# A change to a kernel

A Trainium2 kernel in raw Bass. Each change is traced through the code before it is run; then its result is given, and at the end why.

## The inputs

The reference program's inputs, by name, type and shape:

~~~text
L0_attn_x: float32 [4, 1024, 128]
L0_attn_wq: float32 [128, 32]
L0_attn_bq: float32 [32]
L0_attn_wqc: float32 [32, 0]
L0_attn_bqc: float32 [0]
L0_attn_wqr: float32 [128, 128]
L0_attn_bqr: float32 [128]
L0_attn_wkv: float32 [128, 32]
L0_attn_bkv: float32 [32]
L0_attn_wkr: float32 [128, 128]
L0_attn_bkr: float32 [128]
L0_attn_wkc: float32 [32, 0]
L0_attn_bkc: float32 [0]
L0_attn_wv: float32 [32, 128]
L0_attn_bv: float32 [128]
L0_attn_wo: float32 [128, 128]
L0_attn_bo: float32 [128]
L0_ffn_ln_scale: float32 [128]
L0_ffn_ln_bias: float32 [128]
L0_ffn_gate_w: float32 [8, 128]
L0_ffn_Wg: float32 [8, 128, 256]
L0_ffn_Wu: float32 [8, 128, 256]
L0_ffn_Wd: float32 [8, 256, 128]
L0_ffn_sWg: float32 [128, 256]
L0_ffn_sWu: float32 [128, 256]
L0_ffn_sWd: float32 [256, 128]
~~~

## The kernel

This version passes the check below. Parts that the changes do not touch are left out, as marked.

~~~python
from contextlib import ExitStack
import numpy as np
import concourse.bass as bass
from concourse import mybir
F32 = mybir.dt.float32
F32R = mybir.dt.float32r
BF16 = mybir.dt.bfloat16
I32 = mybir.dt.int32
ALU = mybir.AluOpType
ACT = mybir.ActivationFunctionType
AX_X = mybir.AxisListType.X
P = 128
B, S, E = 4, 1024, 128
H, HD = 16, 8
# ... lines 15 to 19 left out
CT = 512
NT = CT // P
CHUNKS = B * S // CT
PAIRS = CHUNKS // 2
GH = 4
NG = H // GH
G = B * NG
QT = S // P
VW = HD + 1
ROWS = 9 * HD
MROWS = ROWS + 3
KROWS = 96
PAIR_OF_ONES = float(np.array([0x3F803F80], np.uint32).view(np.float32)[0])
DMA = 16
# ... lines 34 to 47 left out
def wait(eng, sem, value):
    if value > 0:
        eng.wait_ge(sem, value)
STEPS = [
# ... lines 52 to 62 left out
NS = len(STEPS)
HALF0 = 3
PTN = 4
LAG = 2
# ... lines 67 to 98 stand in the diff
FULL_AT = (G - 2, 34)
EARLY_TILES = 24
# ... lines 101 to 106 left out
UNITS = [(q, 0, PAIR_T) for q in range(PAIRS)]
def chunks_of(u):
    q, lo, hi = UNITS[u]
# ... lines 110 to 127 left out
        for slot, items in enumerate(wide_items(g)):
# ... lines 129 to 135 left out
WIDE = wide_order()
def used_after(kind, g, which):
    return next(n + 1 for _, _, k, gg, w, n in WIDE if (k, gg, w) == (kind, g, which))
def block_kernel(nc, x_d, wq_d, wqs_d, bq_d, wk_d, wks_d, bk_d, wkv_d, bkv_d, wv_d, bv_d, wo_d, bo_d,
# ... lines 140 to 142 left out
    vd = nc.dram_tensor("v_ones", (B, P, QT, H * VW), F32, kind="Internal").ap()
# ... lines 144 to 150 left out
    with ExitStack() as top:
        ps = top.enter_context(nc.psum_tensor("ps", [P, 8, CT], F32))
        psw = ps[:, :, :].rearrange("p b n -> p (b n)")
        def sb(stack, name, shape, dt=F32):
            return stack.enter_context(nc.sbuf_tensor(name, shape, dt))
        def sem(stack, name):
            return stack.enter_context(nc.semaphore(name))
# ... lines 158 to 166 left out
        identb = sb(top, "identb", [P, P], BF16)
        neghalf = sb(top, "neghalf", [P, NT])
        RING = 3
# ... lines 170 to 175 stand in the diff
        mask = sb(top, "mask", [P, S])
        unread = x1[:].rearrange("p h t e -> p h (t e)").bitcast(BF16)
# ... lines 178 to 200 stand in the diff
        def fill_rows(sp, a, r, lo, hi, value):
            return sp.dma_start(a[lo:hi, r].rearrange("p h s -> p (h s)").bitcast(F32), const_d[value].partition_broadcast(hi - lo))
        def scores_for_max(pe, odd, g, which):
            hh, tiles = MAX_ITEMS[which]
            for qi, col in tiles:
                width = P * (qi + 1)
# ... lines 207 to 213 stand in the diff
            hh, tiles = MAX_ITEMS[which]
            wait(dve, wide_used, n - 1)
            for qi, col in tiles:
                width = P * (qi + 1)
                last = nc.vector.tensor_tensor_reduce(
                    out=unread[:, odd, col:col + width], in0=psw[:, 2 * CT * odd + col:2 * CT * odd + col + width],
# ... lines 220 to 225 stand in the diff
            last.then_inc(steps, 1)
            dve.wait_ge(steps, base + 1)
# ... lines 228 to 230 left out
            dve.wait_ge(steps, base + 2)
            nc.vector.tensor_scalar_add(ve, mv[:, :, 1], EPS).then_inc(steps, 1)
        with ExitStack() as one:
# ... lines 234 to 275 left out
            v_ready = sem(one, "v_ready")
            v_ok = sem(one, "v_ok")
            stored = [sem(one, f"stored{p}") for p in range(2)]
            NSTORE = 7
            GROUP0_AT = CHUNKS - 4
            FILL_AT = [1, 2, 3]
# ... lines 282 to 286 left out
            def _(sp):
# ... lines 288 to 292 left out
                def store(j, p):
                    c = 2 * j + p
                    at = slice(p * CT, (p + 1) * CT)
                    sp.wait_ge(v_ok, c + 1)
                    qb, kb, vb = qd[j], kd[j], vd[j]
                    sp.dma_start(vb[:, NT * p:NT * p + NT, :], v_st[:, p]).then_inc(stored[p], DMA)
                    sp.wait_ge(low_ok, 2 * c + 2)
                    for i in range(3):
# ... lines 301 to 319 stand in the diff
            def _(pool):
                nc.gpsimd.memset(neghalf[:], -0.5)
                nc.gpsimd.memset(identf[:], 0.0)
                nc.gpsimd.memset(identb[:], 0.0)
                nc.gpsimd.memset(v_st[:], 1.0).then_inc(ones_ok, 1)
                pool.wait_ge(ones_ok, 1)
                for m in (identf, identb):
                    last = nc.gpsimd.affine_select(out=m[:], in_=m[:], compare_op=ALU.not_equal, fill=1.0, base=0,
                                                   pattern=[[-1, P]], channel_multiplier=1)
                last.then_inc(ident_ok, 1)
                nc.gpsimd.memset(mask[:], 0.0).then_inc(mask_ok, 1)
                pool.wait_ge(mask_ok, 1)
                nc.gpsimd.affine_select(out=mask[:, S - P:], in_=mask[:, S - P:], compare_op=ALU.is_ge, fill=NEG, base=0,
                                        pattern=[[-1, P]], channel_multiplier=1).then_inc(mask_ok, 1)
# ... lines 334 to 359 left out
                for j in range(PAIRS):
                    pair(j)
# ... lines 362 to 367 stand in the diff
                                 (w_qs[:], wqs_d), (w_k[:], wk_d), (w_ks[:], wks_d), (cols[:, 2:4], bk_d),
                                 (w_v[0:DC, :], wv_d), (w_v[DC:DC + 1, :], bv_d)):
                    act.dma_start(dst, src).then_inc(w_in, DMA)
                def keep_xT(c, p):
                    act.wait_ge(xT_ready, c + 1)
                    wait(act, proj, 5 * (c - 1))
                    act.activation(xnT[:, p], ps[:, B_XT], ACT.Copy).then_inc(xT_ok, 1)
# ... lines 375 to 389 left out
                def part_mid(c, p, i):
                    act.wait_ge(rest_ok, 2 * c + i + 1)
                    act.activation(parts[:, p, i, 1], rest[:, p, i], ACT.Copy).then_inc(mid_ok, 1)
                def pair(j):
                    for p in range(2):
                        c = 2 * j + p
                        act.wait_ge(proj, 5 * c + 1)
                        wait(act, v_ready, c - 1)
# ... lines 398 to 404 left out
                        wait(act, stored[p], DMA * NSTORE * j)
                        for i in range(2):
# ... lines 407 to 411 left out
                            if i == 0:
                                act.wait_ge(v_ready, c + 1)
                                act.activation(v_st[:, p].rearrange("p t (h w) -> p (t h) w", w=VW)[:, :, 0:HD],
                                               ps[:, B_V].rearrange("p (th w) -> p th w", w=HD), ACT.Copy).then_inc(v_ok, 1)
                        if exists(c + 2, CHUNKS):
                            normalize_act(c + 2, p)
                for j in range(PAIRS):
# ... lines 419 to 424 stand in the diff
                    c = 2 * j + p
                    dve.wait_ge(x_ok[p], DMA * (j + 1))
                    ln_stats(dve, ln, 3 * c, x1[:, p], st1[:, p], mv1[:, p], ve1[:, p])
                def normalize(c, p):
                    dve.wait_ge(rstd_ok, c + 1)
                    nc.vector.scalar_tensor_tensor(nb1[:, p], mv1[:, p, :, 0], -1.0, rstd1[:, p], ALU.mult,
                                                   ALU.mult).then_inc(nb_ok, 1)
                    for t in range(BY_DVE):
                        last = nc.vector.tensor_scalar(x1[:, p, t], x1[:, p, t], mv1[:, p, t, 0:1], rstd1[:, p, t:t + 1],
                                                       ALU.subtract, ALU.mult)
# ... lines 435 to 442 left out
                def pair(j):
                    for p in range(2):
# ... lines 445 to 447 left out
                        for i in range(4):
                            dst, table = ((direct[:, p, i // 2], cos), (ps[:, 1 + i], sin))[i % 2]
                            dve.wait_ge(proj, 5 * c + 2 + i)
                            nc.vector.scalar_tensor_tensor(dst, ps[:, 1 + i], cols[:, i:i + 1],
                                                           table[:, at], ALU.add, ALU.mult).then_inc(rope, 1)
                            if i % 2:
                                dve.wait_ge(rope, 4 * c + i + 1)
                                nc.vector.tensor_tensor(direct[:, p, i // 2], direct[:, p, i // 2],
                                                        ps[:, 1 + i], ALU.add).then_inc(added, 1)
# ... lines 457 to 460 left out
                                    normalize(c + 2, p)
                for j in range(PAIRS):
# ... lines 463 to 471 stand in the diff
                    pe.wait_ge(xn_ok, c + 1)
                    pe.wait_ge(xn_act, c + 1)
# ... lines 474 to 481 left out
                def pair(j):
                    for p in range(2):
# ... lines 484 to 500 left out
                        last.then_inc(v_ready, 1)
                for j in range(PAIRS):
                    pair(j)
# ... lines 504 to 512 stand in the diff
        xfT = sb(top, "rows_turned", [P, 2, CT])
        xs = sb(top, "rows", [P, 2, 2, NT, XW])
# ... lines 515 to 606 left out
        def row_scale(pool, u):
            _, lo, hi = UNITS[u]
# ... lines 609 to 634 left out
        def keep_at(act, c, bank):
            act.wait_ge(at_turned, c + 1)
            wait(act, projected, c - 1)
            act.activation(x1T[:, c % 2], ps[:, bank], ACT.Copy).then_inc(at_kept, 1)
        def keep_proj(act, c, bank):
            act.wait_ge(projected, c + 1)
            act.activation(at_of(c).rearrange("p t e -> p (t e)"), ps[:, bank], ACT.Copy).then_inc(proj_kept, 1)
        def keep_xf(act, c, bank):
# ... lines 643 to 645 left out
            act.activation(xfT[:, c % 2], ps[:, bank], ACT.Copy).then_inc(xfT_ok, 1)
        def exps(act, u):
            _, lo, hi = UNITS[u]
            act.wait_ge(rt, RT * u + R1)
            act.activation(ex[:, lo:hi], lg[:, lo:hi], ACT.Exp).then_inc(ex_ok, 1)
        def prepare(dve, part):
# ... lines 652 to 662 left out
            elif part == 4:
                v.tensor_scalar(gate_s[:], gate[:], cols[:, 4:5], None, ALU.mult).then_inc(set_up, 1)
# ... lines 665 to 690 left out
        def shift(dve, k, c):
            dve.wait_ge(rstd_ok[k], c + 1)
            v.scalar_tensor_tensor(nb[:, k, c], mv[:, k, c, :, 0], -1.0, rstd[:, k, c], ALU.mult,
                                   ALU.mult).then_inc(shifted[k], 1)
# ... lines 695 to 702 left out
        def row_var_of(dve, u, part):
            _, lo, hi = UNITS[u]
            of = chunks_of(u)
            a = rr2[:, 0, lo:hi].rearrange("p (c t) -> p c t", t=NT)
            if part == 0:
                dve.wait_ge(rstd_ok[1], of.stop)
                wait(dve, row_root, u)
                v.tensor_tensor(a, rstd[:, 1, of], rstd[:, 1, of], ALU.mult).then_inc(row_var, 1)
            elif part == 1:
                dve.wait_ge(row_var, 3 * u + 1)
                v.tensor_tensor(a, a, mv[:, 1, of, :, 1], ALU.mult).then_inc(row_var, 1)
# ... lines 714 to 721 left out
        def scaled(dve, c, bank):
# ... lines 723 to 725 left out
            v.tensor_tensor(lg[:, i], ps[:, bank, c % 2 * NT * NE:(c % 2 + 1) * NT * NE].rearrange("p (t e) -> p t e", e=NE),
                            rr2[:, 1, i].unsqueeze(2).to_broadcast([P, NT, NE]), ALU.mult).then_inc(lg_ok, 1)
        def route1(dve, u, part):
            _, lo, hi = UNITS[u]
            n, l = RT * u, lg[:, lo:hi]
            if part == 0:
                dve.wait_ge(lg_ok, chunks_of(u).stop)
                v.tensor_tensor(l, l, base_lg[:].unsqueeze(1).to_broadcast([P, hi - lo, NE]), ALU.add).then_inc(rt, 1)
# ... lines 734 to 739 left out
        def route2(dve, u, part):
# ... lines 741 to 747 left out
            elif part == 1:
                dve.wait_ge(rt, n + 2)
                v.tensor_tensor(pr[:, i], ex[:, i], each(sc[:, 1, i]), ALU.mult).then_inc(rt, 1)
                dve.wait_ge(rt, n + 3)
                v.reduce_max(sc[:, 2, i], pr[:, i], AX_X).then_inc(rt, 1)
            elif part == 2:
# ... lines 754 to 756 left out
                v.tensor_tensor(tmp[:, i], tmp[:, i], rank[:, i], ALU.mult).then_inc(rt, 1)
# ... lines 758 to 762 left out
            elif part == 4:
                dve.wait_ge(rt, n + 8)
                v.scalar_tensor_tensor(pr[:, i], oh[:, 0, i], -2.0, pr[:, i], ALU.mult, ALU.add).then_inc(rt, 1)
                dve.wait_ge(rt, n + 9)
                v.reduce_max(sc[:, 4, i], pr[:, i], AX_X).then_inc(rt, 1)
            elif part == 5:
# ... lines 769 to 771 left out
                v.tensor_tensor(tmp[:, i], tmp[:, i], rank[:, i], ALU.mult).then_inc(rt, 1)
# ... lines 773 to 777 left out
            elif part == 7:
                dve.wait_ge(rt, n + 14)
                v.tensor_tensor(oh_b[:, q % 2, i], oh[:, 0, i], oh[:, 1, i], ALU.add).then_inc(rt, 1)
                dve.wait_ge(rt, n + 15)
                v.reduce_sum(sc[:, 6], oh_b[:, q % 2, i].rearrange("p t e -> p e t"), AX_X).then_inc(rt, 1)
            elif part == 8:
                dve.wait_ge(rt, n + 16)
                v.tensor_tensor(seen[:, u + 1], seen[:, u], sc[:, 6], ALU.add).then_inc(rt, 1)
                v.tensor_tensor(sc[:, 7, i], sc[:, 2, i], sc[:, 4, i], ALU.add).then_inc(rt, 1)
# ... lines 787 to 791 left out
            elif part == 10:
# ... lines 793 to 795 left out
                for k in range(2):
                    v.tensor_tensor(xs[:, lo // NT:hi // NT, k, :, COL_W],
                                    sc[:, 2 + 2 * k, i].rearrange("p (c t) -> p c t", t=NT),
                                    sc[:, 7, i].rearrange("p (c t) -> p c t", t=NT), ALU.mult).then_inc(rt, 1)
        R2_PARTS = 11
        def route3(dve, u, bank, at=0):
            _, lo, hi = UNITS[u]
            dve.wait_ge(ranked, u + 1)
            v.tensor_tensor(pr[:, lo:hi], ps[:, bank, at:at + (hi - lo) * NE].rearrange("p (t e) -> p t e", e=NE), region[:, lo:hi],
                            ALU.add).then_inc(rt, 1)
        def places(dve, u):
# ... lines 807 to 809 left out
            v.tensor_tensor(tmp[:, i], oh[:, 0, i], pr[:, i], ALU.mult).then_inc(rt, 1)
            v.tensor_tensor(ex[:, i], oh[:, 1, i], pr[:, i], ALU.mult).then_inc(rt, 1)
# ... lines 812 to 815 left out
        def turn_at(pe, c, bank):
            pe.wait_ge(wide_used, used_after("out", NG * (c // 2 + 1) - 1, c % 2))
# ... lines 818 to 844 left out
        def ranks(pe, u, bank, at=0):
# ... lines 846 to 855 left out
            nc.tensor.matmul(ps[:, bank, at:at + n].rearrange("p (t e) -> p t e", e=NE), ones_b[:],
                             seen[:, u].unsqueeze(1).to_broadcast([P, hi - lo, NE]),
# ... lines 858 to 876 stand in the diff
            TILE_RING = 9
            ring_words = 4 * CT
            q_words, k_words = (a[:].rearrange("p r h s -> p (r h s)").bitcast(F32) for a in (q_space, k_space))
            qw, kw = ([a[:, r * ring_words:(r + 1) * ring_words] for r in range(RING)] for a in (q_words, k_words))
# ... lines 881 to 1000 left out
            def hi(act, c):
# ... lines 1002 to 1008 left out
                act.activation(x_hi[:, c % 2], rows_of(c), ACT.Copy).then_inc(hi_ok, 1)
# ... lines 1010 to 1014 left out
            def get_y(eng, c, k):
                rows = slice(TOKENS * k + CT * c, TOKENS * k + CT * (c + 1))
                eng.dma_start(y_in(c)[:, k], y_d[rows].rearrange("(p t) e -> p t e", p=P)).then_inc(y_got[c], DMA)
# ... lines 1018 to 1020 left out
            def sync_behind(sp):
# ... lines 1022 to 1034 left out
                def tiles_to_row(of, a, n):
                    for dst, i in ((w_at, 0), (row_at, 1)):
                        sp.dma_start(dst[0:1, a:a + n], of[0:n, i:i + 1]).then_inc(tiles_in, DMA)
# ... lines 1038 to 1042 left out
                sp.wait_ge(pv_done, NS * G)
# ... lines 1044 to 1065 left out
                for p in range(2):
                    sp.wait_ge(sent[p], scattered(PAIRS))
# ... lines 1068 to 1092 left out
                for p in range(2):
                    sp.wait_ge(y_out[p], DMA * PAIRS)
# ... lines 1095 to 1125 left out
            def scalar_behind(act):
# ... lines 1127 to 1132 left out
                def keep_shared(c):
                    act.wait_ge(sh_down, c + 1)
                    act.activation(shared(c).rearrange("p t e -> p (t e)"), ps[:, B_DOWN],
                                   ACT.Copy).then_inc(sh_kept, 1)
# ... lines 1137 to 1216 left out
            def vector_behind(dve):
# ... lines 1218 to 1263 left out
                def total():
# ... lines 1265 to 1361 left out
                def destination(q):
# ... lines 1363 to 1366 left out
                    v.scalar_tensor_tensor(dump[:, r], xt[:, r, :, COL_ID], float(PICKS), tab[:, T_DUMP + 2 * q:T_DUMP + 2 * q + 2],
                                           ALU.is_ge, ALU.mult).then_inc(dump_ok, 1)
                    dve.wait_ge(dump_ok, q + 1)
                    v.tensor_tensor(to[:, r], dump[:, r], xt[:, r, :, COL_ID], ALU.add).then_inc(to_ok, 1)
                def tile_h(q):
# ... lines 1372 to 1374 left out
                    v.tensor_tensor(hu[:, q % 2].rearrange("p (i n) -> p i n", i=2),
                                    gs[:, q % 2].rearrange("p (i n) -> p i n", i=2), ps[:, b:b + 2, INTER:],
                                    ALU.mult).then_inc(h_ok, 1)
# ... lines 1378 to 1381 left out
                def out_row(c):
# ... lines 1383 to 1385 left out
                    v.tensor_tensor(yo[:, c % 2], yn[:, c % 2], x_mid(c), ALU.add).then_inc(yo_ok, 1)
# ... lines 1387 to 1443 left out
            def tensor_behind(pe, item):
# ... lines 1445 to 1483 left out
                pe.wait_ge(exp_ok, GH * NS * G)
# ... lines 1485 to 1487 left out
                pe.wait_ge(wide_used, ALL_WIDE)
                pe.wait_ge(proj_kept, A + 1)
                turn_at(pe, Z, B_ROWS[1])
                pe.wait_ge(oT_ok, 2 * G)
# ... lines 1492 to 1587 left out
                down(FRONT)
                gate_up(FRONT + 1, 1)
# ... lines 1590 to 1597 stand in the diff
            def bank_of(p):
                return 2 * (p % 2)
            @block.sync
            def _(sp):
# ... lines 1602 to 1620 stand in the diff
                def side(g, slot):
                    q, r = side_pair(g), g % NG
# ... lines 1623 to 1629 left out
                    if (g, slot) in XF_BACK:
                        c = XF_BACK.index((g, slot))
                        begun(g, slot)
                        if c == 0:
                            sp.wait_ge(pv_done, NS * (G - 2))
# ... lines 1635 to 1641 left out
                    for i in range(2):
# ... lines 1643 to 1648 left out
                        if (r, slot) == (2, 26 + 4 * i):
                            copy_rows(sp, c)
# ... lines 1651 to 1684 stand in the diff
                        root(pool, 0, 2 * q)
                        root(pool, 0, 2 * q + 1)
# ... lines 1687 to 1693 left out
                    if q >= 1 and r in (0, 1) and 1 <= s < NS - 1 or g == G - 1 and s >= 2:
                        pool.wait_ge(exp_ok, GH * NS * g + GH * (s + 1))
                    if q >= 0 and r == 3 and g < G - 1 and s >= NS - 2:
                        scatter(pool, q, s - (NS - 2))
                    if q >= 1 and r == 0 and 1 <= s < NS - 1:
# ... lines 1699 to 1701 left out
                    if g == G - 1 and s >= 2:
                        for i in ([0], [1], [2, 3], [4, 5], [6, 7], [8], [9], [10])[s - 2]:
# ... lines 1704 to 1713 stand in the diff
                        for col in DIAGS[s]:
# ... lines 1715 to 1722 stand in the diff
            def _(act):
                def keep_out(g, half):
                    act.wait_ge(pv_done, NS * g + (HALF0, NS)[half])
                    if g > 0:
                        act.wait_ge(wide_used, used_after("out", g - 1, half))
                    act.activation(oT[:, half], ps[:, B_O + half], ACT.Copy).then_inc(oT_ok, 1)
# ... lines 1729 to 1751 left out
                for g in range(G):
                    for s in range(NS):
                        width = sum(n for _, _, n, _ in STEPS[s][1])
                        wait(act, pv_done, NS * g + s - PTN + 1)
                        for hh in range(GH):
                            n = GH * NS * g + GH * s + hh
                            act.wait_ge(score_ready, n + 1)
                            act.activation(expT[:, (NS * g + s) % PTN, hh, 0:width], ps[:, B_S + hh % 2, 0:width],
                                           ACT.Exp, scale=SCALE).then_inc(exp_ok, 1)
                            side(g, GH * s + hh)
                        if s == LAG and g > 0:
                            keep_out(g - 1, 1)
                        if s == HALF0 + LAG:
                            keep_out(g, 0)
                keep_out(G - 1, 1)
# ... lines 1767 to 1773 stand in the diff
                        scaled(dve, 2 * g, bank_of(p))
                    elif kind == "logits1":
                        scaled(dve, 2 * g + 1, bank_of(p))
                    elif kind == "ranks":
                        route3(dve, g, bank_of(p))
                    elif kind == "base":
                        keep_base(dve, bank_of(p))
                    elif kind == "full":
                        dve.wait_ge(full_ok, 1)
                        v.tensor_copy(counts[:, 0], ps[:, bank_of(p), 0:NE]).then_inc(full_ok, 1)
                    elif kind == "max":
                        dve.wait_ge(wide_ready, n + 1)
                        if which == 0:
# ... lines 1787 to 1797 stand in the diff
                        v.reciprocal(rsum[:, which], o[:, :, HD]).then_inc(recip_ok, 1)
                        dve.wait_ge(recip_ok, 2 * g + which + 1)
                        wait(dve, mid_ok, 2 * (g // NG) - 2)
                        to_rows = at_all[:, g // NG % 2, which, :, g % NG * GH * HD:(g % NG + 1) * GH * HD]
                        v.tensor_tensor(to_rows.rearrange("p t (h d) -> p t h d", d=HD),
                                        o[:, :, 0:HD].rearrange("p (t h) d -> p t h d", h=GH),
                                        rsum[:, which].rearrange("p (t h) -> p t h", h=GH).unsqueeze(3).to_broadcast([P, NT, GH, HD]),
                                        ALU.mult).then_inc(wide_used, 1)
# ... lines 1806 to 1870 left out
                def early_table(part):
                    k = kcol[:]
                    if part == 0:
# ... lines 1874 to 1876 left out
                        v.tensor_scalar(full_n[:], counts[:, 0], 1.0 / P, 1.0 / (2 * P) - 0.5, ALU.mult, ALU.add).then_inc(table1, 1)
                        dve.wait_ge(table1, 2)
                        v.tensor_scalar_add(full_n[:], full_n[:], ROUND).then_inc(table1, 1)
                    elif part == 1:
# ... lines 1881 to 1883 left out
                        v.tensor_tensor(tri1[:], upto_of, full_n[:].unsqueeze(1).to_broadcast([P, NE, NE]),
                                        ALU.mult).then_inc(table1, 1)
# ... lines 1886 to 1890 left out
                    elif part == 3:
                        dve.wait_ge(table1, 7)
                        v.reduce_sum(at1[:, 0:1], le1[:, 0], AX_X).then_inc(table1, 1)
                        v.tensor_tensor(le1[:, 1], le1[:, 0], full_n[:], ALU.mult).then_inc(table1, 1)
                    elif part == 4:
                        dve.wait_ge(table1, 8)
                        v.tensor_scalar(tiles1[:, 0:1], at1[:, 0:1], float(NE - 1), 2.0 * INTER, ALU.min, ALU.mult).then_inc(table1, 1)
                        dve.wait_ge(table1, 9)
                        v.reduce_sum(at1[:, 1:2], le1[:, 1], AX_X).then_inc(table1, 1)
                        v.scalar_tensor_tensor(at1[:, 2:3], at1[:, 0:1], float(REGION // P), k, ALU.mult, ALU.add).then_inc(table1, 1)
                    elif part == 5:
# ... lines 1902 to 1904 left out
                        v.tensor_scalar(tiles1[:, 1:2], at1[:, 3:4], float(P), None, ALU.mult).then_inc(table1, 1)
# ... lines 1906 to 1913 left out
                def halve(dve, e):
                    if e == 0:
                        dve.wait_ge(late_in, DMA * LATE)
# ... lines 1917 to 1925 stand in the diff
                        side(g, slot)
                        for p, _, at, *rest in items:
                            if at == slot:
                                item(p, *rest)
# ... lines 1930 to 1932 left out
                item(len(WIDE) - 1, *WIDE[-1][2:])
                vector_behind(dve)
            @block.tensor
            def _(pe):
                def reuse(p):
                    _, _, kind, g, _, n = WIDE[p - 2]
                    if n is not None:
                        pe.wait_ge(wide_used, n + 1)
# ... lines 1941 to 1956 left out
                def item(p, kind, g, which, n):
                    odd = p % 2
                    reuse(p)
                    if kind in ("turn0", "turn1"):
                        turn_at(pe, 2 * g + int(kind[-1]), bank_of(p))
                    elif kind in ("project0", "project1"):
                        project(pe, 2 * g + int(kind[-1]), bank_of(p))
                    elif kind in ("xf0", "xf1"):
                        turn_xf(pe, 2 * g + int(kind[-1]), bank_of(p))
                    elif kind == "logits0":
                        logits(pe, 2 * g, bank_of(p))
                    elif kind == "logits1":
                        logits(pe, 2 * g + 1, bank_of(p))
                    elif kind == "ranks":
                        ranks(pe, g, bank_of(p))
                    elif kind == "full":
                        pe.wait_ge(rt, RT * (EARLY_PAIRS - 1) + R1 + 17)
                        nc.tensor.matmul(ps[:, bank_of(p), 0:NE], ones_b[:], seen[:, EARLY_PAIRS], start=True,
                                         stop=True).then_inc(full_ok, 1)
                    elif kind == "base":
                        pe.wait_ge(set_up, 8)
                        nc.tensor.matmul(ps[:, bank_of(p), 0:NE], lnb_all[:], gate[:], start=True,
                                         stop=True).then_inc(base_ok, 1)
                    elif kind == "max":
                        if which == 0:
# ... lines 1982 to 1991 stand in the diff
                            last = nc.tensor.transpose(ps[:, 2 * odd, t * P:(t + 1) * P], oT[:, which, t::NT],
                                                       identf[:])
                        last.then_inc(wide_ready, 1)
                def product(g, s, part):
                    half, segs = STEPS[s]
                    first, end = s in (0, HALF0), s in (HALF0 - 1, NS - 1)
                    if part == 0:
# ... lines 1999 to 2004 stand in the diff
                              for o in range(0, n, CT // 2)]
                    cut = (len(pieces) + 1) // 2
                    for i, (kt, q0, n, col) in list(enumerate(pieces))[slice(0, cut) if part == 0 else slice(cut, None)]:
                        at = q0 - CT * half
                        for hh in range(GH):
                            last = nc.tensor.matmul(
                                ps[32 * hh:32 * hh + VW, B_O + half, at:at + n], vr[:, g % RING, kt, hh * VW:(hh + 1) * VW],
                                expT[:, (NS * g + s) % PTN, hh, col:col + n], start=first and i == 0,
                                stop=end and i == len(pieces) - 1)
                    if part == (len(pieces) > 1):
                        last.then_inc(pv_done, 1)
                def product_behind(g, s, part):
                    if s >= LAG:
# ... lines 2018 to 2039 stand in the diff
                                    item(p, *rest)
                            if hh % 2:
                                product_behind(g, s, hh // 2)
                for s in range(NS - LAG, NS):
                    for part in range(2):
                        product(G - 1, s, part)
                tensor_behind(pe, item)
# ... lines 2047 to 2082 left out
~~~

## The check

Each version is built for the chip and then run in the instruction-level simulator with its race detector on. The run must end, and the outputs must be finite and agree with the reference within bounds. A version can fail by a data race, a semaphore race, a deadlock, NaN or inf, wrong values, a read of memory that it has not written, or a refusal by the build. The simulator fills memory that was never written with NaN and refuses most reads of bytes that still belong to an earlier tile.

## Change 1, to the kernel above

~~~diff
--- before.py
+++ after.py
@@ -67,32 +67,40 @@
 DIAGS = [[col for kt, q0, n, col in segs if q0 == kt * P] for _, segs in STEPS]
 DIAG_UNTIL = [sum(len(d) for d in DIAGS[:s + 1]) for s in range(NS)]
 NDIAG = DIAG_UNTIL[-1]
-HEAD_ITEMS = [[(7, 0)], [(3, 0), (0, CT)], [(6, 0)], [(2, 0), (1, CT)], [(5, 0)], [(4, 0)]]
-MAX_ITEMS = [(hh, tiles) for hh in range(GH) for tiles in HEAD_ITEMS]
+FIRST_ITEMS = [[(3, 0), (0, CT)], [(2, 0), (1, CT)]]
+SECOND_ITEMS = [[(7, 0)], [(6, 0)], [(5, 0)], [(4, 0)]]
+MAX_ITEMS = [(hh, tiles) for part in (FIRST_ITEMS, SECOND_ITEMS) for hh in range(GH) for tiles in part]
 NM = len(MAX_ITEMS)
-EARLY = 8
-IN_ONE = 18
+NM0 = GH * len(FIRST_ITEMS)
+OWN_FROM = NM0 + 8
 def wide_items(g):
+    def maxima_of(off, a, b):
+        return [("max", off, i) for i in range(a, b)]
     if g == -1:
-        seq = [("max", 1, i) for i in range(NM)]
-        return [seq[:IN_ONE + 1] + [("neg", 1, 0)] + seq[IN_ONE + 1:] + [("neg", 1, 1)]]
-    nxt = [("max", 1, i) for i in range(0 if g == 0 else EARLY, NM)] if g + 1 < G else []
-    neg = [("neg", 1, 0), ("neg", 1, 1)] if g + 1 < G else []
-    early = [("max", 2, i) for i in range(EARLY)] if g + 2 < G else []
-    prev = [("out", -1, 1)] if g > 0 else []
+        return [maxima_of(1, 0, NM0 + 2) + [("neg", 1, 0)] + maxima_of(1, NM0 + 2, OWN_FROM)]
+    more = g + 1 < G
+    slots = [[] for _ in range(GH * NS)]
     if g == 0:
-        seq = nxt[:17] + neg[:1] + nxt[17:22] + [("out", 0, 0)] + nxt[22:] + early[:4] + neg[1:] + early[4:]
+        for i, item in enumerate(maxima_of(0, OWN_FROM, NM)):
+            slots[i // 2].append(item)
+        begin, lead = (NM - OWN_FROM) // 2, 2
     else:
-        seq = nxt[:11] + prev + neg[:1] + nxt[11:] + early[:1] + [("out", 0, 0)] + early[1:4] + neg[1:] + early[4:]
-    slots, at = [[] for _ in range(GH * NS)], 0
-    for i, item in enumerate(seq):
-        at = max(at, i * (GH * NS - 1) // max(N_ITEMS, len(seq)))
+        begin, lead = 0, 4
+    seq = maxima_of(1, 0, lead if more else 0) + [("neg", 0, 1)] + maxima_of(1, lead, NM0 + 4 if more else lead)
+    seq += [("out", -1, 1)] if g > 0 else []
+    seq += (maxima_of(1, NM0 + 4, NM0 + 6) + [("neg", 1, 0)] + maxima_of(1, NM0 + 6, NM0 + 10)) if more else []
+    seq += [("out", 0, 0)] + (maxima_of(1, NM0 + 10, NM) if more else [])
+    costs = [{"max": 6 if which < NM0 else 8, "neg": 2, "out": 8}[kind] for kind, _, which in seq]
+    total, at, sofar = max(sum(costs), 200), begin, 0
+    for item, cost in zip(seq, costs):
+        at = max(at, begin + sofar * (GH * NS - 1 - begin) // total)
         if item[0] == "out":
             at = max(at, GH * (LAG + 2 + (0 if item[2] else HALF0 - 1)))
+        if item[:2] == ("neg", 0):
+            at = max(at, begin + 5 if begin == 0 else begin + 2)
         slots[at].append(item)
+        sofar += cost
     return slots
-N_FIRST = NM + 2
-N_ITEMS = NM + 2 + 2
 SIDE = {"turn0": (0, 17), "turn1": (0, 20), "project0": (0, 24), "project1": (0, 27),
         "xf0": (2, 22), "xf1": (2, 25), "logits0": (2, 28), "logits1": (2, 31), "ranks": (3, 27)}
 BASE_AT = (NG - 1, 30)
@@ -170,6 +178,7 @@
         x1 = sb(top, "x_in", [P, 2, NT, E])
         q_space = sb(top, "q_space", [P, RING, GH, S], BF16)
         qr = q_space[0:KROWS]
+        qv = qr.rearrange("p r h s -> p r (h s)").rearrange("p r (f h t) -> p r f h t", f=2, h=GH)
         k_space = sb(top, "k_space", [P, RING, GH, S], BF16)
         kr = k_space[0:KROWS]
         vr = sb(top, "vr", [P, RING, QT, GH * VW])
@@ -178,23 +187,34 @@
         mx = sb(top, "mx", [P, 2, GH * QT])
         wide_ready = sem(top, "wide_ready")
         wide_used = sem(top, "wide_used")
-        IN_DMAS = 10
+        left = sb(top, "left", [P, 2, GH * QT // 2])
+        negs = sb(top, "negs", [P, 2, 2, 3, GH, QT // 2], BF16)
+        negT = sb(top, "negT", [3 * GH * QT // 2, 2, P], BF16)
+        zeroed = sem(top, "zeroed")
+        split = sem(top, "split")
+        neg_in = [[sem(top, f"neg_in{r}_{f}") for f in range(2)] for r in range(RING)]
+        v_in = [sem(top, f"v_in{r}") for r in range(RING)]
+        B_S, B_O = 4, 6
+        IN_DMAS = 12
         group_in = [sem(top, f"group_in{r}") for r in range(RING)]
         rows_in = sem(top, "rows_in")
         mask_ok = sem(top, "mask_ok")
         late_in = sem(top, "late_in")
         ident_ok = sem(top, "ident_ok")
         LATE = 10
-        def load_group(sp, g, pieces=range(4)):
+        def load_group(sp, g, pieces=range(5)):
             b, hg, r = g // NG, g % NG, g % RING
             qg, kg = (a[b, hg * GH:(hg + 1) * GH].rearrange("h s d t -> (s d) h t") for a in (qd, kd))
             for i in pieces:
                 if i == 3:
-                    sp.dma_start(vr[:, r], vd[b][:, :, hg * GH * VW:(hg + 1) * GH * VW]).then_inc(group_in[r], DMA)
                     fill_rows(sp, qr, r, ROWS, MROWS, 0).then_inc(group_in[r], DMA)
                     continue
+                if i == 4:
+                    sp.dma_start(vr[:, r], vd[b][:, :, hg * GH * VW:(hg + 1) * GH * VW]).then_inc(v_in[r], DMA)
+                    continue
                 row, end = 3 * HD * i, 3 * HD * (i + 1)
-                sp.dma_start(qr[row:end, r], qg).then_inc(group_in[r], DMA)
+                for f in range(2):
+                    sp.dma_start(qv[row:end, r, f], qg[:, :, CT * f:CT * (f + 1)]).then_inc(group_in[r], DMA)
                 sp.dma_start(kr[row:end - i * HD, r], kg[i * HD:]).then_inc(group_in[r], DMA)
                 if i:
                     sp.dma_start(kr[end - i * HD:end, r], kg[0:i * HD]).then_inc(group_in[r], DMA)
@@ -207,7 +227,7 @@
                 for lo in range(0, width, CT):
                     hi = min(width, lo + CT)
                     at = 2 * CT * odd + col
-                    last = nc.tensor.matmul(psw[:, at + lo:at + hi], qr[:, g % RING, hh, qi * P:(qi + 1) * P],
+                    last = nc.tensor.matmul(psw[:, at + lo:at + hi], qv[:, g % RING, qi // NT, hh, P * (qi % NT):P * (qi % NT + 1)],
                                             kr[:, g % RING, hh, lo:hi], start=True, stop=True)
             last.then_inc(wide_ready, 1)
         def maxima(dve, n, odd, g, which):
@@ -220,6 +240,34 @@
                     in1=mask[:, S - width:], scale=1.0, scalar=NEG, op0=ALU.add, op1=ALU.max,
                     accum_out=mx[:, g % 2, QT * hh + qi:QT * hh + qi + 1])
             last.then_inc(wide_used, 1)
+        def split_neg(pool, g, f):
+            pool.wait_ge(wide_used, used_after("max", g, (NM0, NM)[f] - 1))
+            base = 10 * g + 5 * f
+            n = [negs[:, g % 2, f, s] for s in range(3)]
+            m = mx[:, g % 2].rearrange("p (h q) -> p h q", q=QT)[:, :, QT // 2 * f:QT // 2 * (f + 1)]
+            l = left[:, f].rearrange("p (h q) -> p h q", q=QT // 2)
+            nc.gpsimd.tensor_scalar(n[0], m, -1.0, None, ALU.mult).then_inc(split, 1)
+            pool.wait_ge(split, base + 1)
+            nc.gpsimd.tensor_tensor(l, m, n[0], ALU.add).then_inc(split, 1)
+            pool.wait_ge(split, base + 2)
+            nc.gpsimd.tensor_scalar(n[1], l, -1.0, None, ALU.mult).then_inc(split, 1)
+            pool.wait_ge(split, base + 3)
+            nc.gpsimd.tensor_tensor(l, l, n[1], ALU.add).then_inc(split, 1)
+            pool.wait_ge(split, base + 4)
+            nc.gpsimd.tensor_scalar(n[2], l, -1.0, None, ALU.mult).then_inc(split, 1)
+        def turn_neg(pe, odd, g, f):
+            pe.wait_ge(split, 10 * g + 5 * (f + 1))
+            nc.tensor.transpose(psw[0:3 * GH * QT // 2, 2 * CT * odd:2 * CT * odd + P // 2].bitcast(BF16),
+                                negs[:, g % 2, f].rearrange("p s h q -> p (s h q)"), identb[:]).then_inc(wide_ready, 1)
+        def keep_neg(dve, n, odd, g, f):
+            dve.wait_ge(wide_ready, n + 1)
+            if g > 0:
+                dve.wait_ge(neg_in[(g - 1) % RING][f], DMA * ((g - 1) // RING + 1))
+            nc.vector.tensor_copy(negT[:, f, :], psw[0:3 * GH * QT // 2, 2 * CT * odd:2 * CT * odd + P // 2]
+                                  .bitcast(BF16)).then_inc(wide_used, 1)
+        def place_neg(eng, g, f):
+            eng.wait_ge(wide_used, used_after("neg", g, f))
+            eng.dma_start(qv[ROWS:MROWS, g % RING, f].rearrange("p h t -> p (h t)"), negT[:, f, :]).then_inc(neg_in[g % RING][f], DMA)
         def ln_stats(dve, steps, base, src, st, mv, ve):
             for t in range(NT):
                 last = nc.vector.bn_stats(st[:, t, :], src[:, t, :])
@@ -301,19 +349,21 @@
                         for which, dst in enumerate((qb, kb)):
                             sp.dma_start(dst[:, i, :, at], parts[:, p, which, i]).then_inc(stored[p], DMA)
                 for c in range(1, CHUNKS):
-                    store((c - 1) // 2, (c - 1) % 2)
-                    if c in FILL_AT:
-                        r = FILL_AT.index(c)
-                        fill_rows(sp, kr, r, ROWS, KROWS, 1).then_inc(rows_in, DMA)
-                        fill_rows(sp, qr, r, MROWS, KROWS, 0).then_inc(rows_in, DMA)
                     if c == GROUP0_AT:
                         sp.wait_ge(rows_in, DMA * 2 * RING)
                         for i in range(2):
                             sp.wait_ge(stored[i], DMA * NSTORE)
                     if c >= GROUP0_AT:
-                        load_group(sp, 0, [c - GROUP0_AT])
+                        load_group(sp, 0, [(0, 1, 2, 4)[c - GROUP0_AT]])
+                    store((c - 1) // 2, (c - 1) % 2)
+                    if c == 1:
+                        load_group(sp, 0, [3])
+                    if c in FILL_AT:
+                        r = FILL_AT.index(c)
+                        fill_rows(sp, kr, r, ROWS, KROWS, 1).then_inc(rows_in, DMA)
+                        fill_rows(sp, qr, r, MROWS, KROWS, 0).then_inc(rows_in, DMA)
+                store(PAIRS - 1, 1)
                 load_group(sp, 1)
-                store(PAIRS - 1, 1)
                 for p in range(2):
                     sp.wait_ge(stored[p], DMA * NSTORE * PAIRS)
             @block.gpsimd
@@ -362,6 +412,7 @@
                 part_rest(CHUNKS - 1, 1, 1)
                 for i in range(2):
                     part_low(CHUNKS - 1, 1, i)
+                split_neg(pool, 0, 0)
             @block.scalar
             def _(act):
                 for dst, src in ((w_kv[:], wkv_d), (w_q[:], wq_d), (b_kv[:], bkv_d), (cols[:, 0:2], bq_d),
@@ -419,6 +470,11 @@
                     pair(j)
                 for i in range(2):
                     part_mid(CHUNKS - 1, 1, i)
+                act.wait_ge(mask_ok, 2)
+                act.wait_ge(v_ready, CHUNKS)
+                for i in range(2):
+                    act.activation(ps[:, B_O + i], mask[:, 0:CT], ACT.Copy).then_inc(zeroed, 1)
+                place_neg(act, 0, 0)
             @block.vector
             def _(dve):
                 def stats(j, p):
@@ -463,9 +519,12 @@
                     pair(j)
                 dve.wait_ge(mask_ok, 2)
                 dve.wait_ge(xT_ready, CHUNKS)
-                for k in range(IN_ONE):
-                    dve.wait_ge(wide_ready, k + 1)
-                    maxima(dve, k, k % 2, 0, k)
+                for g, _, kind, of, which, n in WIDE:
+                    if g == -1 and kind == "max":
+                        dve.wait_ge(wide_ready, n + 1)
+                        maxima(dve, n, n % 2, of, which)
+                    elif g == -1:
+                        keep_neg(dve, n, n % 2, of, which)
             @block.tensor
             def _(pe):
                 def turn(c, p):
@@ -504,9 +563,13 @@
                 pe.wait_ge(added, 2 * CHUNKS)
                 pe.wait_ge(xT_ok, CHUNKS)
                 pe.wait_ge(group_in[0], DMA * IN_DMAS)
-                for k in range(IN_ONE):
-                    wait(pe, wide_used, k - 1)
-                    scores_for_max(pe, k % 2, 0, k)
+                for g, _, kind, of, which, n in WIDE:
+                    if g == -1:
+                        wait(pe, wide_used, n - 1)
+                        if kind == "max":
+                            scores_for_max(pe, n % 2, of, which)
+                        else:
+                            turn_neg(pe, n % 2, of, which)
         at_all = sb(top, "attn_rows", [P, 2, 2, NT, E])
         x_rows = sb(top, "x_rows", [P, 2, NT, E])
         x1T = sb(top, "attn_turned", [P, 2, CT])
@@ -858,19 +921,13 @@
                              start=False, stop=True).then_inc(ranked, 1)
         with ExitStack() as two:
             expT = sb(two, "expT", [P, PTN, GH, CT])
-            left = sb(two, "left", [P, 2, 2 * QT])
-            negs = sb(two, "negs", [P, 2, 2, 2, 3, QT], BF16)
-            negT = sb(two, "negT", [2 * 3 * QT, 2, P], BF16)
             oT = sb(two, "oT", [P, 2, CT])
             rsum = sb(two, "rsum", [P, 2, NT * GH])
             w_hi_ok = sem(two, "w_hi_ok")
             w_lo_ok = sem(two, "w_lo_ok")
-            zeroed = sem(two, "zeroed")
-            neg_in = [[sem(two, f"neg_in{r}_{f}") for f in range(2)] for r in range(RING)]
             score_ready = sem(two, "score_ready")
             exp_ok = sem(two, "exp_ok")
             masked = sem(two, "masked")
-            split = sem(two, "split")
             pv_done = sem(two, "pv_done")
             oT_ok = sem(two, "oT_ok")
             recip_ok = sem(two, "recip_ok")
@@ -1590,8 +1647,6 @@
                 down(FRONT + 1)
                 for c in range(FRONT + 1, CHUNKS):
                     sum_rows(c)
-            B_S, B_O = 4, 6
-            NEG_DMAS = 2
             block = two.enter_context(nc.Block())
             def of_group(g):
                 return [(p, *e) for p, e in enumerate(WIDE) if e[0] == g]
@@ -1602,19 +1657,13 @@
                 def load(g):
                     wait(sp, pv_done, NS * (g - RING + 1))
                     load_group(sp, g)
-                def place_neg(g, f):
-                    for h in range(2):
-                        sp.dma_start(qr[ROWS:MROWS, g % RING, 2 * f + h, :],
-                                     negT[3 * QT * h:3 * QT * (h + 1), f, :]).then_inc(neg_in[g % RING][f], DMA)
-                for f in range(2):
-                    sp.wait_ge(wide_used, used_after("neg", 0, f))
-                    place_neg(0, f)
                 for dst, src in ((wo[:], wo_d), (bo_all[:], bo_d.partition_broadcast(P)), (gate[:], gate_d),
                                  (cols[:, 4:5], lns_d), (cols[:, 5:6], lnb_d), (tab[:], tab_d.partition_broadcast(P)),
                                  (w_gu[:, 0:NE, 0:INTER], wg_d.rearrange("e h i -> h e i")),
                                  (w_gu[:, 0:NE, INTER:], wu_d.rearrange("e h i -> h e i")),
                                  (w_gu[:, NE, 0:INTER], swg_d), (w_gu[:, NE, INTER:], swu_d)):
                     sp.dma_start(dst, src).then_inc(late_in, DMA)
+                LOAD_AT = GH * LAG
                 XF_BACK = [(G - 2, 10), (G - 2, 14), (G - 2, 18), (G - 2, 22), (G - 1, 1), (G - 1, 5)]
                 def begun(g, slot):
                     wait(sp, exp_ok, GH * NS * g + slot)
@@ -1651,34 +1700,17 @@
                         if (r, slot) == (2, 32 + 4 * i):
                             store_xf(sp, c)
                 for g in range(G):
-                    if g + 2 < G:
-                        load(g + 2)
                     items = of_group(g)
                     for slot in range(GH * NS):
+                        if slot == LOAD_AT and g + 2 < G:
+                            load(g + 2)
                         side(g, slot)
                         for p, _, at, kind, gg, which, n in items:
                             if at == slot and kind == "neg":
-                                sp.wait_ge(wide_used, n + 1)
-                                place_neg(gg, which)
+                                place_neg(sp, gg, which)
                 sync_behind(sp)
             @block.gpsimd
             def _(pool):
-                def split_neg(g, f):
-                    pool.wait_ge(wide_used, used_after("max", g, NM // 2 * (f + 1) - 1))
-                    base = 10 * g + 5 * f
-                    m = mx[:, g % 2, 2 * QT * f:2 * QT * (f + 1)]
-                    n = [negs[:, g % 2, f, :, s, :] for s in range(3)]
-                    lf = left[:, f]
-                    m3, l3 = (a.rearrange("p (h q) -> p h q", q=QT) for a in (m, lf))
-                    nc.gpsimd.tensor_scalar(n[0], m3, -1.0, None, ALU.mult).then_inc(split, 1)
-                    pool.wait_ge(split, base + 1)
-                    nc.gpsimd.tensor_tensor(l3, m3, n[0], ALU.add).then_inc(split, 1)
-                    pool.wait_ge(split, base + 2)
-                    nc.gpsimd.tensor_scalar(n[1], l3, -1.0, None, ALU.mult).then_inc(split, 1)
-                    pool.wait_ge(split, base + 3)
-                    nc.gpsimd.tensor_tensor(l3, l3, n[1], ALU.add).then_inc(split, 1)
-                    pool.wait_ge(split, base + 4)
-                    nc.gpsimd.tensor_scalar(n[2], l3, -1.0, None, ALU.mult).then_inc(split, 1)
                 def side(g, s):
                     q, r = side_pair(g), g % NG
                     if q >= 0 and r == 0 and s == 9:
@@ -1704,10 +1736,10 @@
                             scatter(pool, q, i)
                     if g == G - 1 and s == 7:
                         root(pool, 0, A)
-                for f in range(2):
-                    split_neg(0, f)
                 constants(pool)
                 for g in range(G):
+                    if g > 0:
+                        split_neg(pool, g, 1)
                     for s in range(NS):
                         if DIAGS[s]:
                             pool.wait_ge(exp_ok, GH * NS * g + GH * (s + 1))
@@ -1715,8 +1747,10 @@
                             tile = expT[:, (NS * g + s) % PTN, :, col:col + P]
                             nc.gpsimd.affine_select(out=tile, in_=tile, compare_op=ALU.is_ge, fill=0.0, base=0,
                                                     pattern=[[0, GH], [1, P]], channel_multiplier=-1).then_inc(masked, 1)
-                        if s in (HALF0, HALF0 + 3) and g + 1 < G:
-                            split_neg(g + 1, int(s > HALF0))
+                        if g == 0 and s == 1:
+                            split_neg(pool, 0, 1)
+                        if s == HALF0 + 1 and g + 1 < G:
+                            split_neg(pool, g + 1, 0)
                         side(g, s)
                 gpsimd_behind(pool)
             @block.scalar
@@ -1767,7 +1801,6 @@
                 scalar_behind(act)
             @block.vector
             def _(dve):
-                v.memset(ps[:, B_O:B_O + 2, :], 0.0).then_inc(zeroed, 1)
                 def item(p, kind, g, which, n):
                     odd = p % 2
                     if kind == "logits0":
@@ -1787,11 +1820,7 @@
                             wait(dve, split, 10 * (g - 1))
                         maxima(dve, n, odd, g, which)
                     elif kind == "neg":
-                        dve.wait_ge(wide_ready, n + 1)
-                        if g > 0:
-                            dve.wait_ge(neg_in[(g - 1) % RING][which], NEG_DMAS * DMA * ((g - 1) // RING + 1))
-                        v.tensor_copy(negT[:, which, :], psw[0:6 * QT, 2 * CT * odd:2 * CT * odd + P // 2]
-                                      .bitcast(BF16)).then_inc(wide_used, 1)
+                        keep_neg(dve, n, odd, g, which)
                     elif kind == "out":
                         dve.wait_ge(wide_ready, n + 1)
                         o = ps[:, 2 * odd].rearrange("p (n w) -> p n w", w=32)
@@ -1917,9 +1946,6 @@
                     v.tensor_copy(w_hi[:, e], w_gu[:, e]).then_inc(w_hi_ok, 1)
                     dve.wait_ge(w_hi_ok, e + 1)
                     v.tensor_tensor(w_lo[:, e], w_gu[:, e], w_hi[:, e], ALU.subtract).then_inc(w_lo_ok, 1)
-                for p, e in enumerate(WIDE):
-                    if e[0] == -1 and e[5] >= IN_ONE:
-                        item(p, *e[2:])
                 for g in range(G):
                     items = of_group(g)
                     for slot in range(GH * NS):
@@ -1982,10 +2008,7 @@
                             pe.wait_ge(group_in[g % RING], DMA * IN_DMAS * (g // RING + 1))
                         scores_for_max(pe, odd, g, which)
                     elif kind == "neg":
-                        pe.wait_ge(split, 10 * g + 5 * (which + 1))
-                        nc.tensor.transpose(
-                            psw[0:6 * QT, 2 * CT * odd:2 * CT * odd + P // 2].bitcast(BF16),
-                            negs[:, g % 2, which].rearrange("p h s q -> p (h s q)"), identb[:]).then_inc(wide_ready, 1)
+                        turn_neg(pe, odd, g, which)
                     else:
                         pe.wait_ge(oT_ok, 2 * g + which + 1)
                         for t in range(NT):
@@ -1999,6 +2022,8 @@
                         pe.wait_ge(exp_ok, GH * NS * g + GH * (s + 1))
                         if DIAGS[s]:
                             pe.wait_ge(masked, NDIAG * g + DIAG_UNTIL[s])
+                        if s == 0:
+                            pe.wait_ge(v_in[g % RING], DMA * (g // RING + 1))
                         if first:
                             wait(pe, oT_ok, 2 * (g - 1) + half + 1)
                     pieces = [(kt, q0 + o, min(CT // 2, n - o), col + o) for kt, q0, n, col in segs
@@ -2018,22 +2043,19 @@
                         product(g, s - LAG, part)
                     elif g > 0:
                         product(g - 1, s - LAG + NS, part)
-                for p, e in enumerate(WIDE):
-                    if e[0] == -1 and e[5] >= IN_ONE:
-                        item(p, *e[2:])
-                pe.wait_ge(zeroed, 1)
+                pe.wait_ge(zeroed, 2)
                 for g in range(G):
                     items = of_group(g)
                     for s in range(NS):
                         for hh in range(GH):
                             n = GH * NS * g + GH * s + hh
-                            if s == 0 and hh % 2 == 0:
-                                pe.wait_ge(neg_in[g % RING][hh // 2], NEG_DMAS * DMA * (g // RING + 1))
+                            if s in (0, HALF0) and hh == 0:
+                                pe.wait_ge(neg_in[g % RING][s // HALF0], DMA * (g // RING + 1))
                             wait(pe, exp_ok, n - 1)
                             for kt, q0, m, col in STEPS[s][1]:
                                 last = nc.tensor.matmul(ps[:, B_S + hh % 2, col:col + m],
                                                         kr[:, g % RING, hh, kt * P:(kt + 1) * P],
-                                                        qr[:, g % RING, hh, q0:q0 + m], start=True, stop=True)
+                                                        qv[:, g % RING, STEPS[s][0], hh, q0 - CT * STEPS[s][0]:q0 - CT * STEPS[s][0] + m], start=True, stop=True)
                             last.then_inc(score_ready, 1)
                             for p, _, at, *rest in items:
                                 if at == GH * s + hh:
~~~

### Trace

1. Hunks in order.
- `MAX_ITEMS` is reordered by half of the queries, and `wide_items` is rewritten.
- `qv` is a (f h t) view of the q rows.
- `left`, `negs`, `negT`, `zeroed`, `split`, `neg_in` move to top. `v_in` is new, and `IN_DMAS` goes 10 to 12.
- `load_group` has five pieces. `scores_for_max` reads `qv`.
- `split_neg`, `turn_neg`, `keep_neg`, `place_neg` become shared.
- The sync order in block one changes. Pool gains `split_neg(pool, 0, 0)`.
- ScalarE zeroes banks 6 and 7 and places neg (0,0). DVE and PE run all g == -1 items.
- In block two, `load` moves to slot 8, the splits move, the early item loops go, and the waits on `neg_in`, `v_in` and `zeroed` change.

2. Counts in `load_group`. Piece 0 gives 2 q + 1 k = 3, pieces 1 and 2 give 4 each, piece 3 gives 1: 12, equal to `IN_DMAS`. V counts on `v_in[r]`, waited at `s == 0` of `product` with `DMA * (g // RING + 1)`. The next V load into that slot waits `pv_done` of the old group, so two V loads never share a pending count.

3. Does every reader agree on the q layout? A row holds f, h, t with t = 512. Loads write `qv[row:end, r, f]` from `qg[:, :, CT*f:CT*(f+1)]`, [24, 4, 512] on both sides. Maxima read `[qi // NT, hh, P * (qi % NT)...]`; for qi = 5 that is half 1, columns 128 to 255. Scores read `[STEPS[s][0], hh, q0 - CT*half]`. `fill_rows` covers whole rows. They agree.

4. Neg rows. `negs[:, g % 2, f]` is [3, 4, 4] = 48 columns, transposed to 48 partitions in order s, h, q. The destination is 3 rows of 2048 in order h, q, p. Both sides have 6144 elements, and row s takes source partitions 16s to 16s+15. The order matches. `m` and `l` are [P, 4, 4] too.

5. Maxima need rows 72 to 74 of q at zero. Could `place_neg(act, 0, 0)` spoil a maximum still to come? It writes only f = 0. NM = 24, NM0 = 8; which 0 to 7 are qi 0 to 3, the later ones qi 4 to 7, which read f = 1. The split waits on max 7, and the placement waits on the neg copy. For f = 1 the split waits on max 23. No maximum reads an overwritten half.

6. Block one order. `wide_items(-1)` is max 0-9, neg, max 10-15: 17 items, n 0 to 16. PE waits `wide_used >= n-1`, matching two bank pairs (0-1, 2-3). At n = 10 it needs `split >= 5`; Pool needs `wide_used >= 8`, given by DVE. DVE then copies, and ScalarE waits for 11. There is no cycle. In block two, p = 17 continues the parity.

7. Sync in block one. CHUNKS = 8, GROUP0_AT = 4. At c = 4 chunks 0 to 2 have been stored. Can chunk 2 fill the `stored[0] >= 112` wait? ScalarE waits `DMA * NSTORE * j` before `v_st` of chunk 2, and `store` waits `v_ok` first, so chunk 0 had landed. `stored[1]` has only chunk 1. Batch 0 is complete, and pieces 0, 1, 2, 4 follow at c = 4 to 7. Piece 3 goes out at c = 1, on rows apart from the rows 75 to 95 fill.

8. Zeroing. ScalarE copies `mask[:, 0:CT]` into banks 6 and 7 in fp32 after `mask_ok >= 2`. The changed columns start at 896, so the source is zero. PE waits `zeroed >= 2`, which is the two increments. Did another engine still use 6 or 7? The printed rope banks are 1 to 4; `B_V` and `B_XT` are set in left-out lines, though ScalarE reads both itself and waits `v_ready >= CHUNKS`. Maxima stay in banks 0 to 3. No printed line collides.

9. Schedule for g = 0. NS is 10 by the causal widths, 40 slots. Max 16 to 23 take slots 0 to 3, begin = 4. Neg (0,1): 4 + 12*35//200 = 6, raised to 9. PE needs `neg_in[0][1]` at s = 3, slot 12. Pool splits at s = 1, after at most `exp_ok >= 8`. PE reaches slot 9 with scores 0 to 9 issued. SP passes slot 8, where `load(2)` waits for 0, and places at 9. The chain closes before 12.

10. Middle g = 5. Neg (5,1): sofar 24, slot 4. Pool splits it at the group's start after max (5,23), an item of g = 4. Neg (6,0): sofar 106, slot 20. Pool splits at s = 4, at most `exp_ok >= 220`, that is scores through slot 19. Max (6,7) sits at slot 8. `out` (4,1) is at 16, after `keep_out` behind slot 11; `out` (5,0) is at 27, after slot 23. `load(7)` at slot 8 waits `pv_done >= 50`, met by product (4,9) issued by slot 7, and nothing SP must do first stands behind it.
Last g = 15: neg at slot 2, then the outs. For g = 14 all maxima of 15 are present.

11. Reuse of small buffers. `mx[g % 2]`: max (g,0) waits `split >= 10*(g-1)`, and the Pool order (0,0), (0,1), (1,0), (1,1) keeps `base` monotonic. `negT[:, f]`: the copy waits on `neg_in` of g-1, with 16 per placement. At g = 4, ring 0, it waits 32, the second placement there. `negs` and `left`: the split waits on a `wide_used` value later than the previous neg of that f, which orders the last Pool reader too.

12. Ring reuse. `load(g+2)` clears rows of group g-1's slot. Its scores had waited both `neg_in` halves, and `pv_done` closes them. The first maxima of group g+2 come at g+1 slot 0, with `group_in` waited.

13. Removed names `IN_ONE`, `EARLY`, `NEG_DMAS`, `N_FIRST`, `N_ITEMS` have no printed use left. Block one gains 128 + 384 + 512 = 1024 bytes a partition; its total cannot be formed. Block two's sum is unchanged. Operands: bf16 transpose output of even unit-step runs, and GpSimd only touches SBUF, as the Trainium skill's PSUM page demands.

14. Remaining doubt: Pool's `side` at s = 8 and 9 now stands before the split that PE needs at slot 4 of the next group. The printed waits there are `exp_ok` of the finished group; the inside of `scatter` is left out.

15. Weighing: no fault follows from the printed lines. The riskiest new access is placing neg half 0 into q rows while PE still takes maxima from the same slot; the f index in `qv` and the wait on max `NM0 - 1` close it. The forecast is a pass, with a deadlock through unseen Pool waits as the main alternative.

Verdict before the run: it passes the check (chance of passing: 82 in 100).

### Result

The version deadlocked.

~~~text
DeadlockException: Deadlock detected!
simulate(): machine quiescent with 53 timeline(s) still parked — deadlock:
  core 0 I-1066: parked on SemWait { wait: SyncWait { sync_type: semaphore, id: 101, ant_name: Some("wide_used"), wait_mode: sem_ge_imm, wait_value: Some(28), wait_reg: None }, receive_overhead_ns: 0 }
  core 0 I-2125: parked on SemWait { wait: SyncWait { sync_type: semaphore, id: 187, ant_name: Some("exp_ok"), wait_mode: sem_ge_imm, wait_value: Some(8), wait_reg: None }, receive_overhead_ns: 35 }
  core 0 I-3286: parked on SemWait { wait: SyncWait { sync_type: semaphore, id: 186, ant_name: Some("score_ready"), wait_mode: sem_ge_imm, wait_value: Some(8), wait_reg: None }, receive_overhead_ns: 8 }
[cut]
~~~

## Trying a fix

The cut message shows waits for `exp_ok` 8, `score_ready` 8 and `wide_used` 28, without engine names. In group 0, `begin` is 4. `begin + 5 if begin == 0 else begin + 2` parses as a choice between 5 and 6, so neg (0, 1) sits at slot 6, not at the 9 that step 9 assumed. PE stops there for `split` 10. Pool's `split_neg(pool, 0, 1)` at `s == 1` stands behind `exp_ok` 8; ScalarE needs score 7, which PE issues only after slot 6. Seventeen early items, eight maxima and two more give this neg n = 27, hence `wide_used` 28, likely SP's placement. A repair must put the neg at slot 7 or later and before slot 12. Adding 5 in both cases gives 9 and leaves later groups unchanged.

~~~diff
--- before.py
+++ after.py
@@ -98,5 +98,5 @@
             at = max(at, GH * (LAG + 2 + (0 if item[2] else HALF0 - 1)))
         if item[:2] == ("neg", 0):
-            at = max(at, begin + 5 if begin == 0 else begin + 2)
+            at = max(at, begin + 5)
         slots[at].append(item)
         sofar += cost
~~~

Scores 0 to 9 precede the neg at slot 9, so `exp_ok` 8 can arrive, Pool splits, DVE copies and SP places before PE needs `neg_in[0][1]` at slot 12. Order and numbering of the items stay as they were; some maxima only bunch at slot 9. Neg (1, 0) remains at slot 21, behind `exp_ok` 20. No memory is added. The main risk is a later fault hidden by this stop, such as an unseen Pool wait or a race. Chance of passing: 85 in 100.

The patched version stopped with an error in the simulator.

~~~text
RuntimeError: Attempt to update semaphore #144 yo_ok but uncleared and last updated by stored1
~~~

### A second try, on top of the first

The run shows the first fault is gone: the deadlock no longer stops it, and a fault that it hid appears. `yo_ok` holds number 144, last updated by `stored1` from block one's stack. So a late semaphore takes a number that a closed stack gave back uncleared. Numbers 101 for `wide_used`, 186 for `score_ready` and 187 for `exp_ok` fit fresh numbers running out before reuse; that order is likely, since the allocator and `yo_ok` are left out. `zeroed`, `split` and `neg_in` only moved; the three `v_in` are the only added ones. A repair must save three. V can count thirteenth on `group_in`, if SP first waits for the slot's twelve other loads. A wait for twelve then cannot count V, and V keeps its later wait in `product`.

~~~diff
--- before.py
+++ after.py
@@ -194,5 +194,4 @@
         split = sem(top, "split")
         neg_in = [[sem(top, f"neg_in{r}_{f}") for f in range(2)] for r in range(RING)]
-        v_in = [sem(top, f"v_in{r}") for r in range(RING)]
         B_S, B_O = 4, 6
         IN_DMAS = 12
@@ -211,5 +210,6 @@
                     continue
                 if i == 4:
-                    sp.dma_start(vr[:, r], vd[b][:, :, hg * GH * VW:(hg + 1) * GH * VW]).then_inc(v_in[r], DMA)
+                    sp.wait_ge(group_in[r], DMA * ((IN_DMAS + 1) * (g // RING) + IN_DMAS))
+                    sp.dma_start(vr[:, r], vd[b][:, :, hg * GH * VW:(hg + 1) * GH * VW]).then_inc(group_in[r], DMA)
                     continue
                 row, end = 3 * HD * i, 3 * HD * (i + 1)
@@ -2006,5 +2006,5 @@
                     elif kind == "max":
                         if which == 0:
-                            pe.wait_ge(group_in[g % RING], DMA * IN_DMAS * (g // RING + 1))
+                            pe.wait_ge(group_in[g % RING], DMA * ((IN_DMAS + 1) * (g // RING) + IN_DMAS))
                         scores_for_max(pe, odd, g, which)
                     elif kind == "neg":
@@ -2024,5 +2024,5 @@
                             pe.wait_ge(masked, NDIAG * g + DIAG_UNTIL[s])
                         if s == 0:
-                            pe.wait_ge(v_in[g % RING], DMA * (g // RING + 1))
+                            pe.wait_ge(group_in[g % RING], DMA * (IN_DMAS + 1) * (g // RING + 1))
                         if first:
                             wait(pe, oT_ok, 2 * (g - 1) + half + 1)
~~~

The number of semaphores returns to that of the passing kernel, so `yo_ok` should get a fresh number. Each ring slot counts 12 loads, then V as the thirteenth; the next load into the slot follows `pv_done`, after PE's wait for V. SP's new wait depends only on transfers it has already issued, so it closes no cycle. A left-out wait on `group_in`, a different allocation rule or a further hidden race remains possible. Chance of passing: 84 in 100.

The patched version passed the check.

The run confirms that both patches together pass in the simulator; the patched version was not run on a chip. They cure both faults. SP now waits for twelve transfers before each V load, ahead of its later stores and neg placements, and group 0's neg and some maxima move later. The first try's "must put the neg at slot 7 or later" is false: an earlier split by Pool would also do. In the second, "must save three" is unproven; three sufficed, and the allocation rule stayed a guess at left-out lines.

## Why change 1 failed

The first rule is the code's: each engine stands at its `wait_ge` until it is met. Before the change both splits of group 0 stood ahead of Pool's loop, so no exponential of that group stood before them. A chip would hang too, since the Trainium skill's page "Debugging Trainium Hangs" names an unsatisfiable set of semaphore waits as a cause.

The second rule is the check's: a semaphore may not be updated under a number that another one left uncleared. Before the change the kernel created three semaphores fewer. The passing run fits that reading, but the lines that hand out the numbers are not printed.

The trace in hindsight. Step 9 went wrong. It computed 6 and then wrote "raised to 9", but `begin + 5 if begin == 0 else begin + 2` adds 5 only where `begin` is 0. The same step set down that Pool splits after at most `exp_ok` 8, then assumed that PE had issued scores 0 to 9 by the turn.

Step 10 misapplied the same conditional. For g = 5 the neg of half 1 sits in slot 5, not 4. For g = 15 it sits in slot 5, not 2. Neither changes a verdict, because Pool splits at the start of those groups. Step 14 repeats the wrong slot 4 for the next group.

Step 13 added up the bytes but not the semaphores, although step 1 had noted that `v_in` was new. Its three semaphores led to the second fault.

Step 14 looked for the risk in the unseen inside of `scatter`, and step 15 named unseen Pool waits as the main way to a deadlock. The wait that mattered is printed a few lines above `if g == 0 and s == 1:`, in the same pass of the loop over s. So the statement in step 15 that no fault follows from the printed lines is false. Step 15's riskiest access, the placement into q rows, was not the fault. The patched version leaves it as it was.

To carry over. When a change places an item in a computed slot of one engine's order and its producer behind a wait in another's, evaluate the slot with the conditional's real branch. Then check that nothing the producer's wait needs stands behind that item in its engine's order. Count added semaphores as well as added bytes.
